# Two transformer layers with attention and routed mixture-of-experts feed-forward blocks

A Trainium2 kernel in raw Bass, and a series of changes to it. Each change is traced through the code, then its result is given.

The kernel runs two layers over 8 batches of 100 tokens, with one instruction stream per engine ordered only by named semaphores. Layer 0 scatters token rows by expert into `xg_dram`, then works through 20 tiles of 128 rows: the tensor engine transposes each tile into PSUM bank 6, the vector engine copies it to `xgT`, and `gate_up`, Silu, a product, a second transpose and `down` follow. Results go to `yg_dram` and are gathered back per batch for the second layer's cross attention. Layer 1 routes each token to one expert with a fixed capacity, scatters rows to `xe_dram`, and writes expert results to `ye_dram`. GPSIMD gathers those results into `z_sb`, and the vector engine adds them, weighted, to `x_sb` before `sync` stores the output.

## The inputs

The reference program's inputs, by name, type and shape:

~~~text
x: float32 [8, 100, 256]
ctx_1024: float32 [8, 361, 256]
L0_xattn_Wq: float32 [256, 256]
L0_xattn_bq: float32 [256]
L0_xattn_Wk: float32 [256, 256]
L0_xattn_bk: float32 [256]
L0_xattn_Wv: float32 [256, 256]
L0_xattn_bv: float32 [256]
L0_xattn_Wp: float32 [256, 256]
L0_xattn_bp: float32 [256]
L0_ffn_ln_gamma: float32 [256]
L0_ffn_ln_beta: float32 [256]
L0_ffn_router_w: float32 [8, 256]
L0_ffn_gate_up_w: float32 [8, 1536, 256]
L0_ffn_down_w: float32 [8, 256, 768]
L0_ffn_shared_gate_up_w: float32 [512, 256]
L0_ffn_shared_down_w: float32 [256, 256]
L1_xattn_W: float32 [256, 256]
L1_xattn_b: float32 [256]
L1_ffn_router_w: float32 [8, 256]
L1_ffn_w1: float32 [8, 256, 1024]
L1_ffn_b1: float32 [8, 1024]
L1_ffn_w2: float32 [8, 1024, 256]
L1_ffn_b2: float32 [8, 256]
~~~

## The kernel

This version passes the check below. Parts that the changes do not touch are left out, as marked.

~~~python
import math
from collections import namedtuple
from contextlib import ExitStack
import numpy as np
import concourse.bass as bass
from concourse import mybir
NB, TOK, C = 8, 100, 256
KEYS = 361
HEADS = 16
HD = C // HEADS
KC = 2
P = 128
NE = 8
KCH = 3
KR = -(-KEYS // KCH)
KLAST = KEYS - (KCH - 1) * KR
FF0 = 768
FFS = 256
GU = 2 * FF0
FC0 = FF0 // P
EW = KC * GU + FC0 * C
TOPK = 2
TILES = (TOPK * NB * TOK + NE * (P - 1)) // P
SLOTS = TILES * P
FF1 = 1024
FC1 = FF1 // P
CAP = math.ceil(1.5 * NB * TOK / NE)
HALF = CAP // 2
ROWS1 = NE * CAP + NB * TOK
HG = HEADS // KC
KV = P + HG
NT = NB * TOK
HT = NT // 2
SHARED_ORDER = (1, 0)
EPS = 1e-5
MOMENTS = 3
BANK = 512
CONST = [("ident", P), ("headmask", KC * KV), ("earlier", P), ("ones", P), ("expert_m", NB * NE),
         ("tile_edge", NE * (TILES // 2)), ("tile_no", TILES), ("cap_base", NB * NE), ("spare_row", NB), ("minus_half", 1),
         ("zero", C)]
CONST_AT = {}
# ... lines 42 to 45 left out
CONST_W = _at
def constants():
# ... lines 48 to 56 left out
    c["expert_m"][:] = np.tile(np.arange(NE) - NE, NB)
    c["tile_edge"][:] = np.tile(P * np.arange(TILES // 2), NE)
    c["tile_no"][:] = np.arange(TILES)
    c["cap_base"][:] = np.tile(CAP * np.arange(NE), NB)
    c["spare_row"][:] = NE * CAP + TOK * np.arange(NB)[None, :] + t[:, None]
    c["minus_half"][:] = -0.5
    return np.concatenate([c[n] for n, _ in CONST], axis=1)
def after(eng, sem, n):
    if isinstance(n, int) and n <= 0:
        return
    eng.wait_ge(sem, n)
def after_alone(eng, sem, n):
    after(eng, sem, n)
    if not isinstance(n, int):
        eng.nop(nofuse=True)
Beat = namedtuple("Beat", "n half pair")
def beat(j, k):
    return Beat(2 * j + k, k % 2, j + k // 2)
SEMS = """
x0_in x_in consts_in wk_in attn_w_in ctx_even ctx_odd small_in experts_in zeroed
moments0 rstd0 xn_ready xn_transposed xnT_ready
kq_done kq_biased kq_max kq_centered kq_exp v_done v_copied kq_sum kq_recip q_ready vr_ready
kv_done kvm_ready q_transposed qT_ready attn_done den_recip attn_scaled q_plus_bv o_ready o_transposed oT_ready
proj_done x_plus_bp x1_ready
moments1 rstd1 n1_ready moments2 rstd2 n2_ready scaled_by_gamma nrm_ready nrm_kept nrm_transposed nrmT_ready
zero_pad
logitsT_done logitsT_copied logits_done centred exponentials routing_step gap gap_exp both_hot rank_done rank_copied
tile_off slots_ready scattered
sh_up_done sh_silu sh_hid sh_down_done x1s_ready
xg_even xg_odd xg_transposed xgT_ready gu_done silu_done h_ready h_transposed hT_lo hT_hi down_done y_copied y_even y_odd
yg_even yg_odd wx_in ctx2_even ctx2_odd
comb1 x2_ready moments3 rstd3 xn3_ready xn3_transposed xn3T_ready
kT_done kT_ready vT_done vn_ready q1_done q1T_ready score_done score_max neg_max p_ready p_recip p_transposed pT_ready
av_done x3_ready moments4 rstd4 xn4_made xn4_ready xn4_transposed xn4T_ready
r_logitsT_done r_logitsT_copied r_logits_done r_centred r_exponentials r_hots r_rank_done
r_pick r_slots_ready r_scattered
w1_even w1_odd w2_even w2_odd xe_even xe_odd xe_transposed xeT_ready up1_done gelu_done down1_done yT_ready yT_transposed
y1_copied y1_even y1_odd z_first z_second out_ready out_stored
""".split()
Sems = namedtuple("Sems", SEMS)
def two_layers(nc, x_d, ctx_d, proj_w_d, bias_d, rows_d, routers_d, shared_w_d, experts_d, wx_d, bx_d,
               w1_d, b1_d, w2_d, b2_d, consts_d, out_d):
    f32, u32, i32 = mybir.dt.float32, mybir.dt.uint32, mybir.dt.int32
    ACT, ALU, AX = mybir.ActivationFunctionType, mybir.AluOpType, mybir.AxisListType
    ds = bass.ds
    ctx = ExitStack()
    with ctx:
        def sb(name, cols, dt=f32, rows=P):
            return ctx.enter_context(nc.sbuf_tensor(name, [rows, cols], dt))
        s = Sems(*[ctx.enter_context(nc.semaphore(n)) for n in SEMS])
        xg_dram = nc.dram_tensor("rows_by_slot0", (SLOTS, C), f32, kind="Internal").ap()
        yg_dram = nc.dram_tensor("results_by_slot0", (SLOTS, C), f32, kind="Internal").ap()
        xe_dram = nc.dram_tensor("rows_by_slot1", (ROWS1, C), f32, kind="Internal").ap()
        ye_dram = nc.dram_tensor("results_by_slot1", (NE * CAP, C), f32, kind="Internal").ap()
        wres = sb("wres", NE * EW)
        LATE = 2
        class Region:
            def __init__(self, lo, hi, over=wres):
                self.at, self.hi, self.over = lo, hi, over
            def take(self, cols, rows=P):
                ap = self.over[0:rows, self.at:self.at + cols]
                self.at += cols
                assert self.at <= self.hi
                return ap
# ... lines 121 to 128 left out
        vr = ra.take(KCH * KC * KV, KR)
        rc = Region(0, NE * EW)
        wx = rc.take(KC * C)
        bx = rc.take(KC)
        ctxT2 = [rc.take(KC * KEYS) for _ in range(2)]
        kT = [rc.take(KC * KEYS) for _ in range(2)]
        v_nat = rc.take(KCH * C, KR)
        q1T = rc.take(KC * TOK)
        xn3 = rc.take(C, TOK)
        xn3T = rc.take(KC * TOK)
        p_sb = rc.take(KCH * KR, TOK)
        pT = rc.take(KCH * TOK, KR)
        yg = [rc.take(TOPK * C, TOK) for _ in range(2)]
        xn4 = rc.take(C, TOK)
        w1 = [rc.take(KC * FF1) for _ in range(2)]
        w2 = [rc.take(FC1 * C) for _ in range(2)]
        xe = [rc.take(2 * C, HALF) for _ in range(2)]
        xeT = rc.take(KC * CAP)
        hidT = rc.take(FC1 * CAP)
        yT = rc.take(KC * CAP)
        y1 = [rc.take(2 * C, HALF) for _ in range(2)]
        z_sb = rc.take(NB * C, TOK)
        consts = sb("consts", CONST_W)
        def const(name, rows=P):
            at, w = CONST_AT[name]
            return consts[0:rows, at:at + w]
        x_sb = sb("x_sb", NB * C, rows=TOK)
        rows_sb = sb("rows_sb", NB * C, rows=TOK)
        rowsT = sb("rowsT", KC * NT)
        routers = sb("routers", 2 * KC * NE)
        b1 = sb("b1", NE * FC1)
        b2 = sb("b2", NE * KC)
        shared_w = sb("shared_w", KC * 2 * FFS + KC * C)
        sh_hT = sb("sh_hT", KC * NT)
        work = sb("work", 2 * C + KC * P + 3 * FF0 + 2 * C)
        rt = Region(0, work.shape[1], work)
        xg = [rt.take(C) for _ in range(2)]
# ... lines 166 to 213 left out
        psum = ctx.enter_context(nc.psum_tensor("psum", [P, 8 * BANK], f32))
        def bank(n, cols=BANK, rows=P, at=0):
            return psum[0:rows, n * BANK + at:n * BANK + at + cols]
        ident = const("ident")
        def split(ap, n):
            return ap.rearrange("p (n m) -> p n m", n=n)
        def each(ap, m):
            return ap.unsqueeze(2).to_broadcast([ap.shape[0], ap.shape[1], m])
        def row(t, n, w=C):
            return t[:, ds(n * w, w)]
        def ctx_half(b):
            return (s.ctx_even, s.ctx_odd)[b.half]
        def run_beats(eng, step):
            def peeled(t):
                step(*[beat(0, t - back) if 0 <= t - back < NB else None for back in range(4)])
            for t in range(3):
                peeled(t)
            with eng.Fori(0, (NB - 3) // 2, 1) as j:
                for k in range(3, 5):
                    step(*[beat(j, k - back) for back in range(4)])
            for t in range(NB - 1, NB + 3):
                peeled(t)
        block = ctx.enter_context(nc.Block())
        @block.sync
        def _(sp):
            def load_ctx(b):
                sp.dma_start(split(ctxT[b.half], KC)[:, :, 0:KEYS],
                             ctx_d[ds(b.n, 1)].rearrange("b p (k n) -> (b p) k n", k=KC)).then_inc(ctx_half(b), 16)
            def load_weights(lo, hi, sem):
                at = slice(lo * KC * C, hi * KC * C)
                sp.dma_start(proj_w[:, at], proj_w_d[:, at]).then_inc(sem, 16)
# ... lines 245 to 251 left out
            def load_expert(n):
                sp.dma_start(wres[:, ds(n * EW, EW)], experts_d[ds(n, 1)].rearrange("e p n -> (e p) n")).then_inc(s.experts_in, 16)
# ... lines 254 to 267 left out
            def load_rows0(i):
                half = (s.xg_even, s.xg_odd)[i.half]
                sp.dma_start(xg[i.half], xg_dram[ds(i.n * P, P), :]).then_inc(half, 16)
            after(sp, s.scattered, 16 * TOPK * NB)
            load_rows0(beat(0, 0))
# ... lines 273 to 281 left out
            def load_ctx2(b):
                sp.dma_start(split(ctxT2[b.half], KC), ctx_d[ds(b.n, 1)].rearrange("b p (k n) -> (b p) k n", k=KC)).then_inc((s.ctx2_even, s.ctx2_odd)[b.half], 16)
            load_ctx2(beat(0, 0))
            load_ctx2(beat(0, 1))
            def load_w1(e):
                sp.dma_start(w1[e.half], w1_d[ds(e.n, 1)].rearrange("e p n -> (e p) n")).then_inc((s.w1_even, s.w1_odd)[e.half], 16)
            def load_w2(e):
                sp.dma_start(w2[e.half], w2_d[ds(e.n, 1)].rearrange("e p n -> (e p) n")).then_inc((s.w2_even, s.w2_odd)[e.half], 16)
# ... lines 290 to 296 left out
            def load_rows1(e):
                sp.dma_start(split(xe[e.half], 2), xe_dram[ds(e.n * CAP, CAP), :].rearrange("(m p) c -> p m c", p=HALF)).then_inc((s.xe_even, s.xe_odd)[e.half], 16)
            after(sp, s.r_scattered, 16 * NB)
            load_rows1(beat(0, 0))
# ... lines 301 to 303 left out
                    e = beat(j, k)
                    after(sp, s.xe_transposed, e.n + 1)
                    load_rows1(beat(j, k + 2))
                    after(sp, s.up1_done, FC1 * (e.n + 1))
                    load_w1(beat(j, k + 2))
                    after(sp, s.down1_done, e.n + 1)
                    load_w2(beat(j, k + 2))
            for n in range(NB):
                after(sp, s.out_ready, n + 1)
                sp.dma_start(out_d[n, :, :], row(x_sb, n)).then_inc(s.out_stored, 16)
            sp.wait_ge(s.out_stored, 16 * NB)
        @block.gpsimd
        def _(pool):
            def tt(out, a, b, op):
                return nc.gpsimd.tensor_tensor(out, a, b, op)
            def inverse_deviation(kind, n, steps, rstd_sem):
                after(pool, steps, MOMENTS * (n + 1))
                tt(rstd[kind][:, :], ve[kind][:, :], const("minus_half", TOK), ALU.pow).then_inc(rstd_sem, 1)
            def beat_a(a, b, c, d):
                if c:
                    after(pool, s.x1_ready, c.n)
                    tt(xbp, row(x_sb, c.n), rows4[0:TOK, C:2 * C], ALU.add).then_inc(s.x_plus_bp, 1)
                if b:
                    after(pool, s.kq_recip, b.n + 1)
                    after(pool, s.q_transposed, b.n)
                    tt(split(q_sb, HEADS), split(kqe[0:TOK, 3 * C:4 * C], HEADS),
                       each(kq_r[0:TOK, 3 * HEADS:4 * HEADS], HD), ALU.mult).then_inc(s.q_ready, 1)
                    after(pool, s.o_ready, b.n)
                    pool.wait_ge(s.q_ready, b.n + 1)
                    tt(q_bv, q_sb, rows4[0:TOK, 0:C], ALU.add).then_inc(s.q_plus_bv, 1)
                if d:
                    inverse_deviation(2, d.n, s.moments2, s.rstd2)
                if a and a.n is not NB - 1:
                    inverse_deviation(0, a.n + 1, s.moments0, s.rstd0)
                if d:
                    after(pool, s.n2_ready, d.n + 1)
                    tt(n2, n2, rows4[0:TOK, 2 * C:3 * C], ALU.mult).then_inc(s.scaled_by_gamma, 1)
                    after(pool, s.nrmT_ready, d.n + 1)
                    pool.wait_ge(s.scaled_by_gamma, d.n + 1)
                    tt(nrm, n2, rows4[0:TOK, 3 * C:4 * C], ALU.add).then_inc(s.nrm_ready, 1)
                if a:
                    after(pool, s.kq_max, a.n + 1)
                    tt(split(kq, 4 * HEADS), split(kq, 4 * HEADS), each(kq_m[:, :], HD), ALU.subtract).then_inc(s.kq_centered, 1)
                if c:
                    inverse_deviation(1, c.n, s.moments1, s.rstd1)
            after(pool, s.consts_in, 16)
            inverse_deviation(0, 0, s.moments0, s.rstd0)
            zeros = const("zero")
            pool.dma_start(xg_dram.rearrange("(p s) c -> p s c", p=P),
                           zeros.unsqueeze(1).to_broadcast([P, SLOTS // P, C])).then_inc(s.zeroed, 16)
            pool.dma_start(xe_dram[0:NE * CAP, :].rearrange("(p s) c -> p s c", p=NE * CAP // 10),
                           zeros[0:NE * CAP // 10, :].unsqueeze(1).to_broadcast([NE * CAP // 10, 10, C])).then_inc(s.zeroed, 16)
            after(pool, s.x_in, 16)
            after(pool, s.attn_w_in, 16 * 4)
            run_beats(pool, beat_a)
            pool.wait_ge(s.zeroed, 32)
            pool.wait_ge(s.nrm_kept, NB)
            pool.wait_ge(s.slots_ready, 2)
            for n in range(NB):
                for k in range(TOPK):
                    nc.gpsimd.indirect_dma_start(
                        out=xg_dram, out_offset=bass.IndirectOffsetOnAxis(ap=slots0[:, k * NB + n:k * NB + n + 1], axis=0),
                        in_=rows_sb[:, n * C:(n + 1) * C], in_offset=None).then_inc(s.scattered, 16)
            after(pool, s.y_even, 16 * (TILES // 2 + 1))
            after(pool, s.y_odd, 16 * (TILES // 2 + 1))
            after(pool, s.down_done, TILES)
            for n in range(NB):
                b = beat(0, n)
                after(pool, s.x2_ready, n - 1)
                for k in range(TOPK):
                    nc.gpsimd.indirect_dma_start(
                        out=yg[b.half][:, k * C:(k + 1) * C], out_offset=None, in_=yg_dram,
                        in_offset=bass.IndirectOffsetOnAxis(ap=slots0[:, k * NB + n:k * NB + n + 1], axis=0)
                    ).then_inc((s.yg_even, s.yg_odd)[b.half], 16)
                inverse_deviation(3, n, s.moments3, s.rstd3)
                if n:
                    inverse_deviation(4, n - 1, s.moments4, s.rstd4)
            inverse_deviation(4, NB - 1, s.moments4, s.rstd4)
            pool.wait_ge(s.zeroed, 32)
            pool.wait_ge(s.xn4_ready, NB)
            pool.wait_ge(s.r_slots_ready, 2)
            for n in range(NB):
                nc.gpsimd.indirect_dma_start(
                    out=xe_dram, out_offset=bass.IndirectOffsetOnAxis(ap=slots1[:, n:n + 1], axis=0),
                    in_=rows_sb[:, n * C:(n + 1) * C], in_offset=None).then_inc(s.r_scattered, 16)
            after(pool, s.y1_even, 16 * (NE // 2 + 1))
            after(pool, s.y1_odd, 16 * (NE // 2 + 1))
            for n in range(NB):
                nc.gpsimd.indirect_dma_start(
                    out=z_sb[:, n * C:(n + 1) * C], out_offset=None, in_=ye_dram,
                    in_offset=bass.IndirectOffsetOnAxis(ap=slots1[:, NB + n:NB + n + 1], axis=0)
                ).then_inc((s.z_first, s.z_second)[n // (NB // 2)], 16)
        @block.scalar
        def _(act):
            def copy(out, in_):
                return nc.scalar.copy(out, in_)
            act.dma_start(x_sb[:, 0:C], x_d[:, 0:C]).then_inc(s.x0_in, 16)
            act.dma_start(consts[:, :], consts_d).then_inc(s.consts_in, 16)
            act.dma_start(x_sb[:, C:], x_d[:, C:]).then_inc(s.x_in, 16)
            for counted in (s.nrmT_ready, s.xn4T_ready):
                act.sem_inc(counted, 1)
            for counted in (s.y_even, s.y_odd, s.y1_even, s.y1_odd):
                act.sem_inc(counted, 16)
            def beat_a(a, b, c, d):
                if a:
                    after(act, s.xn_transposed, a.n + 1)
                    after(act, s.kq_done, a.n)
# ... lines 411 to 426 left out
                if d:
                    after(act, s.nrm_ready, d.n + 1)
                    copy(row(rows_sb, d.n), nrm).then_inc(s.nrm_kept, 1)
                    after(act, s.nrm_transposed, d.n + 1)
                    copy(split(rowsT[:, :], KC)[:, :, ds(d.n * TOK, TOK)], split(bank(4, KC * TOK), KC)).then_inc(s.nrmT_ready, 1)
# ... lines 432 to 442 left out
            act.wait_ge(s.gap, 1)
            nc.scalar.activation(tb["egap"][:, :], tb["gap"][:, :], ACT.Exp).then_inc(s.gap_exp, 1)
            act.wait_ge(s.nrm_kept, NB)
            for m, h in enumerate(SHARED_ORDER):
# ... lines 447 to 450 left out
            def tile(i, last):
                for j3 in range(3):
                    after(act, s.gu_done, 3 * i.n + j3 + 1)
                    after(act, s.h_ready, 3 * i.n + j3 - 2)
                    nc.scalar.activation(sg[:, j3 * C:(j3 + 1) * C], bank(j3, C), ACT.Silu).then_inc(s.silu_done, 1)
                if last:
                    result(last)
                after(act, s.h_transposed, 2 * i.n + 2)
                after(act, s.down_done, i.n)
                copy(hT[:, FF0 // 2:], bank(4, FF0 // 2)).then_inc(s.hT_hi, 1)
            def result(i):
                stored = (s.y_even, s.y_odd)[i.half]
                after(act, s.down_done, i.n + 1)
                after(act, stored, 16 * (i.pair + 1))
                copy(y_sb[i.half], bank(5, C)).then_inc(s.y_copied, 1)
                act.wait_ge(s.y_copied, i.n + 1)
                act.dma_start(yg_dram[ds(i.n * P, P), :], y_sb[i.half]).then_inc(stored, 16)
# ... lines 468 to 517 left out
            def expert(e, last):
                for j8 in range(FC1):
                    after(act, s.up1_done, FC1 * e.n + j8 + 1)
                    after(act, s.down1_done, e.n)
                    nc.scalar.activation(hidT[:, j8 * CAP:(j8 + 1) * CAP], bank(j8 % 3, CAP), ACT.Gelu,
                                         bias=b1[:, ds(e.n * FC1 + j8, 1)]).then_inc(s.gelu_done, 1)
                if last:
                    result1(last)
            def result1(e):
                stored = (s.y1_even, s.y1_odd)[e.half]
                after(act, s.yT_transposed, e.n + 1)
                after(act, stored, 16 * (e.pair + 1))
                copy(y1[e.half], bank(6, 2 * C, HALF)).then_inc(s.y1_copied, 1)
                act.wait_ge(s.y1_copied, e.n + 1)
                act.dma_start(ye_dram[ds(e.n * CAP, CAP), :].rearrange("(m p) c -> p m c", p=HALF),
                              split(y1[e.half], 2)).then_inc(stored, 16)
# ... lines 534 to 540 left out
        def _(dve):
            def tt(out, a, b, op):
                return nc.vector.tensor_tensor(out, a, b, op)
            def reduce(out, in_, op):
                return nc.vector.tensor_reduce(out, in_, AX.X, op)
            def moments(kind, b, src, steps):
                nc.vector.bn_stats(bn[kind][:, :], src).then_inc(steps, 1)
                after_alone(dve, steps, MOMENTS * b.n + 1)
                nc.vector.bn_aggr(mv[kind][:, :], bn[kind][:, :]).then_inc(steps, 1)
                dve.wait_ge(steps, MOMENTS * b.n + 2)
                nc.vector.tensor_scalar(ve[kind][:, :], mv[kind][:, 1:2], EPS, None, ALU.add).then_inc(steps, 1)
            def normalise(kind, b, out, src, rstd_sem):
                dve.wait_ge(rstd_sem, b.n + 1)
                return nc.vector.tensor_scalar(out, src, mv[kind][:, 0:1], rstd[kind][:, :], ALU.subtract, ALU.mult)
            def first_norm_moments(b):
                moments(0, b, row(x_sb, b.n), s.moments0)
            def first_norm(b):
                after(dve, s.xn_transposed, b.n)
                normalise(0, b, xn, row(x_sb, b.n), s.rstd0).then_inc(s.xn_ready, 1)
            for t in ctxT:
                nc.vector.memset(split(t, KC)[:, :, KEYS:KCH * KR], 0.0).then_inc(s.zero_pad, 1)
# ... lines 562 to 570 left out
            def beat_a(a, b, c, d):
# ... lines 572 to 600 left out
                if d:
                    normalise(1, d, n1, row(x_sb, d.n), s.rstd1).then_inc(s.n1_ready, 1)
                    dve.wait_ge(s.n1_ready, d.n + 1)
                    moments(2, d, n1, s.moments2)
                if nxt:
                    first_norm_moments(nxt)
                if b:
                    after(dve, s.kv_done, b.n + 1)
                    tt(kvm, bank(6, KC * KV), const("headmask"), ALU.mult).then_inc(s.kvm_ready, 1)
                if d:
                    after(dve, s.nrm_ready, d.n)
# ... lines 612 to 617 left out
                if c:
                    after(dve, s.proj_done, c.n + 1)
                    after(dve, s.x_plus_bp, c.n + 1)
                    if a:
                        after(dve, s.v_copied, a.n + 1)
                    tt(row(x_sb, c.n), bank(3, C, TOK, at=C), xbp, ALU.add).then_inc(s.x1_ready, 1)
                    after_alone(dve, s.x1_ready, c.n + 1)
                    moments(1, c, row(x_sb, c.n), s.moments1)
# ... lines 626 to 629 left out
            def then(ins):
                steps[0] += 1
                ins.then_inc(s.routing_step, 1)
                dve.wait_ge(s.routing_step, steps[0])
            def by_token(n):
                return split(be[n][:, :], NB)
            def probabilities(logits_sem, centred, exponentials):
                after(dve, logits_sem, 1)
                logits = split(bank(2, NB * NE, TOK), NB)
                then(reduce(tb["max"][:, :], logits, ALU.max))
                tt(by_token("cent"), logits, each(tb["max"][:, :], NE), ALU.subtract).then_inc(centred, 1)
                after(dve, exponentials, 1)
                then(reduce(tb["sum"][:, :], by_token("exp"), ALU.add))
                then(nc.vector.reciprocal(tb["rec"][:, :], tb["sum"][:, :]))
                then(tt(by_token("probs"), by_token("exp"), each(tb["rec"][:, :], NE), ALU.mult))
            expert_m = split(const("expert_m", TOK), NB)
            def first_largest(src, top, hot):
                then(reduce(tb[top][:, :], by_token(src), ALU.max))
                then(tt(by_token("eq"), by_token(src), each(tb[top][:, :], NE), ALU.is_equal))
                then(tt(by_token("eqm"), by_token("eq"), expert_m, ALU.mult))
                then(reduce(tb["idx"][:, :], by_token("eqm"), ALU.min))
                then(tt(by_token(hot), expert_m, each(tb["idx"][:, :], NE), ALU.is_equal))
# ... lines 652 to 655 left out
            tt(hots[:, 0:NB * NE], be["hot1"][:, :], be["hot2"][:, :], ALU.add).then_inc(s.both_hot, 1)
            tt(tb["gap"][:, :], tb["top2"][:, :], tb["top1"][:, :], ALU.subtract).then_inc(s.gap, 1)
            after(dve, s.gap_exp, 1)
            then(nc.vector.tensor_scalar(tb["gden"][:, :], tb["egap"][:, :], 1.0, None, ALU.add))
            then(nc.vector.reciprocal(tb["g1"][:, :], tb["gden"][:, :]))
            then(tt(tb["g2"][:, :], tb["egap"][:, :], tb["g1"][:, :], ALU.mult))
            after(dve, s.rank_done, 1)
            nc.vector.tensor_copy(rank[:, :], bank(3, (NB + 1) * NE)).then_inc(s.rank_copied, 1)
            dve.wait_ge(s.rank_copied, 1)
            then(tt(split(over_edge[:, :], NE), each(rank[:, NB * NE:], TILES // 2), split(const("tile_edge"), NE), ALU.is_gt))
            then(reduce(tiles_n[:, :], split(over_edge[:, :], NE), ALU.add))
            then(nc.vector.tensor_tensor_scan(tiles_scan[:, :], tiles_n[:, :], zero8[:, :], 0.0, ALU.add, ALU.add))
            then(tt(first_tile[:, :], tiles_scan[:, :], tiles_n[:, :], ALU.subtract))
            then(nc.vector.tensor_scalar(base_row[:, :], first_tile[:, :], float(P), None, ALU.mult))
            then(tt(by_token("rows"), split(rank[0:TOK, 0:NB * NE], NB),
                    base_row[0:TOK, :].unsqueeze(1).to_broadcast([TOK, NB, NE]), ALU.add))
            for k, (hot, pick, slot) in enumerate((("hot1", "pick1", "slot1"), ("hot2", "pick2", "slot2"))):
                then(tt(be[pick][:, :], be["rows"][:, :], be[hot][:, :], ALU.mult))
                then(reduce(tb[slot][:, :], by_token(pick), ALU.add))
                nc.vector.tensor_copy(slots0[:, k * NB:(k + 1) * NB], tb[slot][:, :]).then_inc(s.slots_ready, 1)
            then(tt(split(tile_cmp[:, :], TILES), each(const("tile_no", 1), NE),
                    tiles_scan[0:1, :].unsqueeze(1).to_broadcast([1, TILES, NE]), ALU.is_ge))
            then(reduce(tile_expert[:, :], split(tile_cmp[:, :], TILES), ALU.add))
            nc.vector.tensor_scalar(tile_off[:, :], tile_expert[:, :], float(NE - 1), float(EW), ALU.min, ALU.mult).then_inc(s.tile_off, 1)
            for m, h in enumerate(SHARED_ORDER):
                for g in range(KC):
                    after(dve, s.sh_silu, KC * m + g + 1)
                    tt(sh_hT[:, g * NT + h * HT:g * NT + (h + 1) * HT], sh_sg[:, g * HT:(g + 1) * HT],
                       bank(4 * h + 2 * g + 1, HT), ALU.mult).then_inc(s.sh_hid, 1)
            for n in range(NB):
                after(dve, s.sh_down_done, n + 1)
                tt(row(x_sb, n), bank(n % 4, C, TOK), row(x_sb, n), ALU.add).then_inc(s.x1s_ready, 1)
            def next_rows(i):
                after(dve, s.xg_transposed, i.n + 1)
                after(dve, s.gu_done, 3 * i.n)
                nc.vector.tensor_copy(xgT, bank(6, KC * P)).then_inc(s.xgT_ready, 1)
            def tile(i, nxt):
                after(dve, s.h_transposed, 2 * i.n)
                for j3 in range(3):
                    after(dve, s.silu_done, 3 * i.n + j3 + 1)
                    tt(h_sb[:, j3 * C:(j3 + 1) * C], sg[:, j3 * C:(j3 + 1) * C], bank(j3, C, at=C), ALU.mult).then_inc(s.h_ready, 1)
                if nxt:
                    next_rows(nxt)
                after(dve, s.h_transposed, 2 * i.n + 1)
                after(dve, s.down_done, i.n)
                nc.vector.tensor_copy(hT[:, 0:FF0 // 2], bank(3, FF0 // 2)).then_inc(s.hT_lo, 1)
            next_rows(beat(0, 0))
            tile(beat(0, 0), beat(0, 1))
            with dve.Fori(0, TILES // 2 - 1, 1) as j:
                for k in range(1, 3):
                    tile(beat(j, k), beat(j, k + 1))
            tile(beat(0, TILES - 1), None)
            def beat_c(a, b, c, nxt):
                if b:
                    after(dve, s.score_done, b.n + 1)
                    reduce(p_max[:, :], bank(6, KEYS, TOK), ALU.max).then_inc(s.score_max, 1)
                    dve.wait_ge(s.score_max, b.n + 1)
                    nc.vector.tensor_scalar(p_neg[:, :], p_max[:, :], -1.0 / math.sqrt(C), None, ALU.mult).then_inc(s.neg_max, 1)
                if nxt:
                    gathered = (s.yg_even, s.yg_odd)[nxt.half]
                    after(dve, gathered, 32 * (nxt.pair + 1))
                    after(dve, s.x1s_ready, NB)
                    y = yg[nxt.half]
                    nc.vector.scalar_tensor_tensor(row(x_sb, nxt.n), y[:, 0:C], tb["g1"][:, ds(nxt.n, 1)], row(x_sb, nxt.n),
                                                   ALU.mult, ALU.add).then_inc(s.comb1, 1)
                    dve.wait_ge(s.comb1, nxt.n + 1)
                    nc.vector.scalar_tensor_tensor(row(x_sb, nxt.n), y[:, C:2 * C], tb["g2"][:, ds(nxt.n, 1)], row(x_sb, nxt.n),
                                                   ALU.mult, ALU.add).then_inc(s.x2_ready, 1)
                    after_alone(dve, s.x2_ready, nxt.n + 1)
                    moments(3, nxt, row(x_sb, nxt.n), s.moments3)
                if a:
                    after(dve, s.vT_done, a.n + 1)
# ... lines 728 to 730 left out
                    nc.vector.tensor_copy(v_nat[0:KLAST, full:], bank(2, C, KLAST, at=full)).then_inc(s.vn_ready, 1)
                if nxt:
                    after(dve, s.xn3_transposed, nxt.n)
                    normalise(3, nxt, xn3, row(x_sb, nxt.n), s.rstd3).then_inc(s.xn3_ready, 1)
                if b:
                    after(dve, s.p_ready, b.n + 1)
                    nc.vector.reciprocal(p_rec[:, :], p_sum[:, :]).then_inc(s.p_recip, 1)
                    dve.wait_ge(s.p_recip, b.n + 1)
                    after(dve, s.av_done, b.n + 1)
                    nc.vector.scalar_tensor_tensor(row(x_sb, b.n), bank(7, C, TOK), p_rec[:, :], row(x_sb, b.n),
                                                   ALU.mult, ALU.add).then_inc(s.x3_ready, 1)
                    after_alone(dve, s.x3_ready, b.n + 1)
                    moments(4, b, row(x_sb, b.n), s.moments4)
                    after(dve, s.xn4_transposed, b.n)
                    normalise(4, b, xn4, row(x_sb, b.n), s.rstd4).then_inc(s.xn4_made, 1)
                    dve.wait_ge(s.xn4_made, b.n + 1)
                    nc.vector.tensor_copy(row(rows_sb, b.n), xn4).then_inc(s.xn4_ready, 1)
            beat_c(beat(0, 0), None, None, beat(0, 0))
            beat_c(beat(0, 1), beat(0, 0), None, beat(0, 1))
# ... lines 750 to 755 left out
            nc.vector.tensor_copy(hots[:, 0:NB * NE], be["hot1"][:, :]).then_inc(s.r_hots, 1)
            then(tt(be["pick2"][:, :], be["hot1"][:, :], const("cap_base", TOK), ALU.mult))
            then(reduce(tb["base"][:, :], by_token("pick2"), ALU.add))
            after(dve, s.r_rank_done, 1)
            tt(be["pick1"][:, :], be["hot1"][:, :], bank(3, NB * NE, TOK), ALU.mult).then_inc(s.r_pick, 1)
            dve.wait_ge(s.r_pick, 1)
            then(reduce(tb["pos"][:, :], by_token("pick1"), ALU.add))
            then(nc.vector.tensor_scalar(tb["kept"][:, :], tb["pos"][:, :], float(CAP), None, ALU.is_lt))
            then(tt(tb["raw"][:, :], tb["base"][:, :], tb["pos"][:, :], ALU.add))
            then(tt(tb["rel"][:, :], tb["raw"][:, :], const("spare_row", TOK), ALU.subtract))
            then(tt(tb["relk"][:, :], tb["rel"][:, :], tb["kept"][:, :], ALU.mult))
            tt(slots1[:, 0:NB], tb["relk"][:, :], const("spare_row", TOK), ALU.add).then_inc(s.r_slots_ready, 1)
            nc.vector.scalar_tensor_tensor(slots1[:, NB:], tb["pos"][:, :], float(CAP - 1), tb["base"][:, :],
                                           ALU.min, ALU.add).then_inc(s.r_slots_ready, 1)
            then(tt(tb["w"][:, :], tb["top1"][:, :], tb["kept"][:, :], ALU.mult))
            def next_rows1(e):
                after(dve, s.xe_transposed, e.n + 1)
                after(dve, s.up1_done, FC1 * e.n)
                nc.vector.tensor_copy(xeT, bank(5, KC * CAP)).then_inc(s.xeT_ready, 1)
            def down1(e):
                after(dve, s.down1_done, e.n + 1)
                for g in range(KC):
                    nc.vector.tensor_scalar(yT[:, g * CAP:(g + 1) * CAP], bank(3 + g, CAP), b2[:, ds(e.n * KC + g, 1)], None,
                                            ALU.add).then_inc(s.yT_ready, 1)
            dve.wait_ge(s.small_in, 16 * 4)
            next_rows1(beat(0, 0))
            with dve.Fori(0, NE - 1, 1) as j:
                e, nxt = Beat(j, 0, 0), Beat(j + 1, 0, 0)
                next_rows1(nxt)
                down1(e)
            down1(beat(0, NE - 1))
            for n in range(NB):
                after(dve, (s.z_first, s.z_second)[n // (NB // 2)], 16 * (NB // 2))
                nc.vector.scalar_tensor_tensor(row(x_sb, n), z_sb[:, n * C:(n + 1) * C], tb["w"][:, n:n + 1], row(x_sb, n),
                                               ALU.mult, ALU.add).then_inc(s.out_ready, 1)
        @block.tensor
        def _(pe):
            mm, tr = nc.tensor.matmul, nc.tensor.transpose
            def weight(n, k):
                return proj_w[:, (n * KC + k) * C:(n * KC + k + 1) * C]
            def keys(half, k, c):
                return split(ctxT[half], KC)[:, k, c * KR:(c + 1) * KR]
            def transpose_rows(bank_no, src, rows=TOK):
                for g in range(KC):
                    last = tr(bank(bank_no, rows, at=g * rows), src[:, g * P:(g + 1) * P], ident[0:rows, 0:rows])
                return last
            pe.wait_ge(s.zero_pad, 5)
            pe.wait_ge(s.wk_in, 16)
            def values(a, c3):
                for k in range(KC):
                    last = mm(bank(2, C, KR, at=c3 * C), keys(a.half, k, c3), weight(2, k), start=k == 0, stop=k == KC - 1)
                return last
            def beat_a(a, b, c, d):
                if a:
                    after(pe, ctx_half(a), 16 * (a.pair + 1))
                    after(pe, s.kq_biased, a.n)
                    for c3 in range(KCH):
# ... lines 813 to 815 left out
                    if isinstance(a.n, int):
                        after(pe, s.attn_w_in, 16 * 4)
                        after(pe, s.consts_in, 16)
                        if a.n >= 4:
                            after(pe, s.nrmT_ready, a.n - 2)
# ... lines 821 to 879 left out
            def ranks(done):
                for n in range(NB):
                    mm(bank(3, (NB - n) * NE, at=(n + 1) * NE), const("ones", TOK),
                       hots[:, n * NE:(n + 1) * NE].unsqueeze(1).to_broadcast([TOK, NB - n, NE]),
                       start=n == 0, stop=False, skip_group_check=True)
                last = mm(bank(3, (NB + 1) * NE), const("earlier", TOK), hots[:, :], start=False, stop=True, skip_group_check=True)
                last.then_inc(done, 1)
# ... lines 887 to 889 left out
            def shared_up(h):
                for g in range(KC):
                    for part in range(2):
                        o = bank(4 * h + 2 * g + part, HT)
                        for k in range(KC):
                            at = k * 2 * FFS + part * FFS + g * P
                            last = mm(o, shared_w[:, at:at + P], rowsT[:, k * NT + h * HT:k * NT + (h + 1) * HT], start=k == 0, stop=k == KC - 1)
                    last.then_inc(s.sh_up_done, 1)
# ... lines 898 to 902 left out
            for n in range(NB):
# ... lines 904 to 908 left out
                last.then_inc(s.sh_down_done, 1)
            def rows_in(i):
                after(pe, (s.xg_even, s.xg_odd)[i.half], 16 * (i.pair + 1))
                after(pe, s.xgT_ready, i.n)
                transpose_rows(6, xg[i.half], P).then_inc(s.xg_transposed, 1)
            def gate_up(i):
                off = pe.value_load(tile_off[0:1, ds(i.n, 1)], min_val=0, max_val=(NE - 1) * EW)
                after(pe, s.xgT_ready, i.n + 1)
                for j3 in range(3):
                    after(pe, s.h_ready, 3 * i.n + j3 - 2)
                    for k in range(KC):
                        last = mm(bank(j3), xgT[:, k * P:(k + 1) * P], wres[:, ds(off + (k * GU + j3 * BANK), BANK)], start=k == 0, stop=k == KC - 1)
                    last.then_inc(s.gu_done, 1)
                return off
            def down(i):
                off = pe.value_load(tile_off[0:1, ds(i.n, 1)], min_val=0, max_val=(NE - 1) * EW)
                after(pe, s.hT_lo, i.n + 1)
                after(pe, s.hT_hi, i.n + 1)
                for k in range(FC0):
                    last = mm(bank(5, C), hT[:, k * P:(k + 1) * P], wres[:, ds(off + (KC * GU + k * C), C)], start=k == 0, stop=k == FC0 - 1)
                last.then_inc(s.down_done, 1)
            def transpose_hidden(i):
                for half in range(2):
                    after(pe, (s.hT_lo, s.hT_hi)[half], i.n)
                    for m in range(FC0 // 2):
                        k = half * (FC0 // 2) + m
                        after(pe, s.h_ready, 3 * i.n + k // 2 + 1)
                        last = tr(bank(3 + half, P, at=m * P), h_sb[:, k * P:(k + 1) * P], ident)
                    last.then_inc(s.h_transposed, 1)
            after(pe, s.tile_off, 1)
            after(pe, s.experts_in, 16 * NE)
            after(pe, s.x1s_ready, NB)
            rows_in(beat(0, 0))
            gate_up(beat(0, 0))
            rows_in(beat(0, 1))
            transpose_hidden(beat(0, 0))
            with pe.Fori(0, TILES // 2 - 1, 1) as j:
                for k in range(1, 3):
                    gate_up(beat(j, k))
                    rows_in(beat(j, k + 1))
                    down(beat(j, k - 1))
                    transpose_hidden(beat(j, k))
            gate_up(beat(0, TILES - 1))
            down(beat(0, TILES - 2))
            transpose_hidden(beat(0, TILES - 1))
            down(beat(0, TILES - 1))
            after(pe, s.wx_in, 32)
            def beat_c(a, b, c):
                if b:
                    after(pe, s.xn3_ready, b.n + 1)
                    after(pe, s.xn4T_ready, b.n)
                    transpose_rows(4, xn3).then_inc(s.xn3_transposed, 1)
                if a:
                    after(pe, (s.ctx2_even, s.ctx2_odd)[a.half], 16 * (a.pair + 1))
                    after(pe, s.kT_ready, KC * a.n)
                    for g in range(KC):
                        for k in range(KC):
                            last = mm(bank(g, KEYS), wx[:, k * C + g * P:k * C + (g + 1) * P], ctxT2[a.half][:, k * KEYS:(k + 1) * KEYS],
# ... lines 967 to 1021 left out
            def rows_in1(e):
                after(pe, (s.xe_even, s.xe_odd)[e.half], 16 * (e.pair + 1))
                after(pe, s.xeT_ready, e.n)
                for k in range(KC):
                    for m in range(2):
                        last = tr(bank(5, HALF, at=k * CAP + m * HALF), xe[e.half][:, m * C + k * P:m * C + (k + 1) * P], ident[0:HALF, 0:HALF])
                last.then_inc(s.xe_transposed, 1)
            def rows_out1(e):
                after(pe, s.yT_ready, KC * (e.n + 1))
                for m in range(2):
                    for g in range(KC):
                        last = tr(bank(6, P, HALF, at=m * C + g * P), yT[:, g * CAP + m * HALF:g * CAP + (m + 1) * HALF], ident)
                last.then_inc(s.yT_transposed, 1)
            def expert(e, last_e, nxt):
                after(pe, (s.w1_even, s.w1_odd)[e.half], 16 * (e.pair + 1))
                after(pe, s.xeT_ready, e.n + 1)
# ... lines 1038 to 1063 left out
def _chunks(w):
    k, n = w.shape
    return w.reshape(k // P, P, n).transpose(1, 0, 2).reshape(P, -1)
def kernel(**inputs):
# ... lines 1068 to 1074 left out
    wide = lambda rows: _np.tile(_np.concatenate([a[n] for n in rows])[None, :], (P, 1))
# ... lines 1076 to 1094 left out
    args = [nc.dram_tensor("in_" + k, v.shape, _mybir.dt.from_np(v.dtype), kind="ExternalInput").ap() for k, v in arrays.items()]
    out = nc.dram_tensor("out_0", (NB, TOK, C), _mybir.dt.float32, kind="ExternalOutput").ap()
# ... lines 1097 to 1100 left out
~~~

## The check

Each version is built for the chip and then run in the instruction-level simulator with its race detector on. The run must end, and the outputs must be finite and agree with the reference within bounds. A version can fail by a data race (a PSUM bank conflict among them), a semaphore race, a deadlock, NaN or inf, wrong values, a read of memory that it has not written, or a refusal by the build. The simulator fills memory that was never written with NaN and refuses most reads of bytes that still belong to an earlier tile.

## Change 1, to the kernel above

~~~diff
--- before.py
+++ after.py
@@ -91,7 +91,7 @@
 r_logitsT_done r_logitsT_copied r_logits_done r_centred r_exponentials r_hots r_rank_done
 r_pick r_slots_ready r_scattered
 w1_even w1_odd w2_even w2_odd xe_even xe_odd xe_transposed xeT_ready up1_done gelu_done down1_done yT_ready yT_transposed
-y1_copied y1_even y1_odd z_first z_second out_ready out_stored
+y1_copied y1_even y1_odd z_even z_odd out_ready out_stored
 """.split()
 Sems = namedtuple("Sems", SEMS)
 def two_layers(nc, x_d, ctx_d, proj_w_d, bias_d, rows_d, routers_d, shared_w_d, experts_d, wx_d, bx_d,
@@ -389,10 +389,11 @@
             after(pool, s.y1_even, 16 * (NE // 2 + 1))
             after(pool, s.y1_odd, 16 * (NE // 2 + 1))
             for n in range(NB):
+                b = beat(0, n)
                 nc.gpsimd.indirect_dma_start(
                     out=z_sb[:, n * C:(n + 1) * C], out_offset=None, in_=ye_dram,
                     in_offset=bass.IndirectOffsetOnAxis(ap=slots1[:, NB + n:NB + n + 1], axis=0)
-                ).then_inc((s.z_first, s.z_second)[n // (NB // 2)], 16)
+                ).then_inc((s.z_even, s.z_odd)[b.half], 16)
         @block.scalar
         def _(act):
             def copy(out, in_):
@@ -785,7 +786,8 @@
                 down1(e)
             down1(beat(0, NE - 1))
             for n in range(NB):
-                after(dve, (s.z_first, s.z_second)[n // (NB // 2)], 16 * (NB // 2))
+                b = beat(0, n)
+                after(dve, (s.z_even, s.z_odd)[b.half], 16 * (b.pair + 1))
                 nc.vector.scalar_tensor_tensor(row(x_sb, n), z_sb[:, n * C:(n + 1) * C], tb["w"][:, n:n + 1], row(x_sb, n),
                                                ALU.mult, ALU.add).then_inc(s.out_ready, 1)
         @block.tensor
~~~

The change renames `z_first` and `z_second` to `z_even` and `z_odd`, alternates the final gathers between them by parity of `n`, and makes each combine wait for `16 * (b.pair + 1)`. Two things are to be checked: whether that count can be reached only once gather `n` has fully landed in `z_sb`, and whether gather and combine pick the same semaphore for every `n`.

`beat(0, n)` gives half `n % 2` and pair `n // 2`. With `NB` = 8, gathers 0, 2, 4 and 6 each add 16 to `z_even`, and combine 0 waits for `16 * (b.pair + 1)` = 16. The GPSIMD loop has no wait between its eight `indirect_dma_start` calls, so gathers 0 and 2 can be in flight together.

The Trainium skill's DMA page states that the 16 of a DMA issued from GPSIMD is sixteen separate +1 writes from engines that finish independently, and that two DMAs in flight on one semaphore can fill each other's count. Eight engines that have posted for both gather 0 and gather 2 bring `z_even` to 16 while the other eight have landed nothing of gather 0. Combine 0 then reads `z_sb[:, 0:C]` too early. Counts 32 and 48 are equally ambiguous; only 64, the total, is not.

Gather and combine both index with `b.half` from the same `beat(0, n)`, so they choose the same semaphore for every `n`. That place holds; the count at the first is a semaphore race.

Verdict: it fails with a semaphore race.

Result: the version failed with a semaphore race.

~~~text
SemaphoreRace: DVE (I-2214) waits for semaphore $244 z_even >= 16, which can be met by Pool (I-601) (incremented it to 16) and also by Pool (I-619) (incremented it to 64): on hardware the wait may pass after either.
~~~

## Change 2, to the kernel above

~~~diff
--- before.py
+++ after.py
@@ -91,7 +91,7 @@
 r_logitsT_done r_logitsT_copied r_logits_done r_centred r_exponentials r_hots r_rank_done
 r_pick r_slots_ready r_scattered
 w1_even w1_odd w2_even w2_odd xe_even xe_odd xe_transposed xeT_ready up1_done gelu_done down1_done yT_ready yT_transposed
-y1_copied y1_even y1_odd z_first z_second out_ready out_stored
+y1_copied y1_even y1_odd z_even z_odd out_ready out_stored
 """.split()
 Sems = namedtuple("Sems", SEMS)
 def two_layers(nc, x_d, ctx_d, proj_w_d, bias_d, rows_d, routers_d, shared_w_d, experts_d, wx_d, bx_d,
@@ -147,7 +147,7 @@
         hidT = rc.take(FC1 * CAP)
         yT = rc.take(KC * CAP)
         y1 = [rc.take(2 * C, HALF) for _ in range(2)]
-        z_sb = rc.take(NB * C, TOK)
+        z_sb = [rc.take(C, TOK) for _ in range(2)]
         consts = sb("consts", CONST_W)
         def const(name, rows=P):
             at, w = CONST_AT[name]
@@ -316,6 +316,12 @@
         def _(pool):
             def tt(out, a, b, op):
                 return nc.gpsimd.tensor_tensor(out, a, b, op)
+            after(pool, s.consts_in, 16)
+            zeros = const("zero")
+            pool.dma_start(xg_dram.rearrange("(p s) c -> p s c", p=P),
+                           zeros.unsqueeze(1).to_broadcast([P, SLOTS // P, C])).then_inc(s.zeroed, 16)
+            pool.dma_start(xe_dram[0:NE * CAP, :].rearrange("(p s) c -> p s c", p=NE * CAP // 10),
+                           zeros[0:NE * CAP // 10, :].unsqueeze(1).to_broadcast([NE * CAP // 10, 10, C])).then_inc(s.zeroed, 16)
             def inverse_deviation(kind, n, steps, rstd_sem):
                 after(pool, steps, MOMENTS * (n + 1))
                 tt(rstd[kind][:, :], ve[kind][:, :], const("minus_half", TOK), ALU.pow).then_inc(rstd_sem, 1)
@@ -348,11 +354,6 @@
                     inverse_deviation(1, c.n, s.moments1, s.rstd1)
             after(pool, s.consts_in, 16)
             inverse_deviation(0, 0, s.moments0, s.rstd0)
-            zeros = const("zero")
-            pool.dma_start(xg_dram.rearrange("(p s) c -> p s c", p=P),
-                           zeros.unsqueeze(1).to_broadcast([P, SLOTS // P, C])).then_inc(s.zeroed, 16)
-            pool.dma_start(xe_dram[0:NE * CAP, :].rearrange("(p s) c -> p s c", p=NE * CAP // 10),
-                           zeros[0:NE * CAP // 10, :].unsqueeze(1).to_broadcast([NE * CAP // 10, 10, C])).then_inc(s.zeroed, 16)
             after(pool, s.x_in, 16)
             after(pool, s.attn_w_in, 16 * 4)
             run_beats(pool, beat_a)
@@ -389,10 +390,12 @@
             after(pool, s.y1_even, 16 * (NE // 2 + 1))
             after(pool, s.y1_odd, 16 * (NE // 2 + 1))
             for n in range(NB):
+                b = beat(0, n)
+                after(pool, s.out_ready, n - 1)
                 nc.gpsimd.indirect_dma_start(
-                    out=z_sb[:, n * C:(n + 1) * C], out_offset=None, in_=ye_dram,
+                    out=z_sb[b.half], out_offset=None, in_=ye_dram,
                     in_offset=bass.IndirectOffsetOnAxis(ap=slots1[:, NB + n:NB + n + 1], axis=0)
-                ).then_inc((s.z_first, s.z_second)[n // (NB // 2)], 16)
+                ).then_inc((s.z_even, s.z_odd)[b.half], 16)
         @block.scalar
         def _(act):
             def copy(out, in_):
@@ -694,11 +697,11 @@
                 for j3 in range(3):
                     after(dve, s.silu_done, 3 * i.n + j3 + 1)
                     tt(h_sb[:, j3 * C:(j3 + 1) * C], sg[:, j3 * C:(j3 + 1) * C], bank(j3, C, at=C), ALU.mult).then_inc(s.h_ready, 1)
-                if nxt:
-                    next_rows(nxt)
                 after(dve, s.h_transposed, 2 * i.n + 1)
                 after(dve, s.down_done, i.n)
                 nc.vector.tensor_copy(hT[:, 0:FF0 // 2], bank(3, FF0 // 2)).then_inc(s.hT_lo, 1)
+                if nxt:
+                    next_rows(nxt)
             next_rows(beat(0, 0))
             tile(beat(0, 0), beat(0, 1))
             with dve.Fori(0, TILES // 2 - 1, 1) as j:
@@ -785,8 +788,9 @@
                 down1(e)
             down1(beat(0, NE - 1))
             for n in range(NB):
-                after(dve, (s.z_first, s.z_second)[n // (NB // 2)], 16 * (NB // 2))
-                nc.vector.scalar_tensor_tensor(row(x_sb, n), z_sb[:, n * C:(n + 1) * C], tb["w"][:, n:n + 1], row(x_sb, n),
+                b = beat(0, n)
+                after(dve, (s.z_even, s.z_odd)[b.half], 16 * (b.pair + 1))
+                nc.vector.scalar_tensor_tensor(row(x_sb, n), z_sb[b.half], tb["w"][:, n:n + 1], row(x_sb, n),
                                                ALU.mult, ALU.add).then_inc(s.out_ready, 1)
         @block.tensor
         def _(pe):
@@ -940,14 +944,14 @@
             after(pe, s.x1s_ready, NB)
             rows_in(beat(0, 0))
             gate_up(beat(0, 0))
+            transpose_hidden(beat(0, 0))
             rows_in(beat(0, 1))
-            transpose_hidden(beat(0, 0))
             with pe.Fori(0, TILES // 2 - 1, 1) as j:
                 for k in range(1, 3):
                     gate_up(beat(j, k))
-                    rows_in(beat(j, k + 1))
                     down(beat(j, k - 1))
                     transpose_hidden(beat(j, k))
+                    rows_in(beat(j, k + 1))
             gate_up(beat(0, TILES - 1))
             down(beat(0, TILES - 2))
             transpose_hidden(beat(0, TILES - 1))
~~~

The change cuts `z_sb` to two alternating buffers with parity semaphores, issues the zeroing DMAs earlier, and moves `rows_in` and `next_rows` to the end of each tile's work. Two things are to be checked: whether `s.out_ready` at `n - 1` keeps each gather off a `z_sb` half still being read, and whether the new `rows_in` and `next_rows` order leaves every wait between `pe` and `dve` satisfiable.

Gather `n` writes `z_sb[b.half]`, with half `n % 2`, behind `after(pool, s.out_ready, n - 1)`. Each final combine adds one to `out_ready` on the vector engine's strict FIFO queue. For `n` = 0 and 1 no wait is emitted and each half is unused. From `n` = 2, count `n - 1` means combine `n - 2`, the previous reader of that half, has finished. Combine `n - 2` had itself waited for `16 * (b.pair + 1)`, so only one gather at a time adds to each parity semaphore.

After `transpose_hidden(i)`, `pe` issues `rows_in(i+1)`, which needs `xgT_ready` at i+1, already given by `next_rows(i)`. `dve` copies `hT` once `h_transposed` is 2i+1 and `down_done` is i; both come from work that `pe` issues before that `rows_in`. `next_rows(i+1)` then finds `xg_transposed` at i+2 and `gu_done` at 3i+3, and raises `xgT_ready` to i+2 for `gate_up(i+1)`. Twenty calls serve 20 tiles.

The zeroing DMAs still follow `consts_in` and precede `pool.wait_ge(s.zeroed, 32)`.

Verdict: it passes the check.

Result: the version passed the check.

## Change 3, on top of change 2

~~~diff
--- before.py
+++ after.py
@@ -700,8 +700,6 @@
                 after(dve, s.h_transposed, 2 * i.n + 1)
                 after(dve, s.down_done, i.n)
                 nc.vector.tensor_copy(hT[:, 0:FF0 // 2], bank(3, FF0 // 2)).then_inc(s.hT_lo, 1)
-                if nxt:
-                    next_rows(nxt)
             next_rows(beat(0, 0))
             tile(beat(0, 0), beat(0, 1))
             with dve.Fori(0, TILES // 2 - 1, 1) as j:
~~~

The change removes the `next_rows(nxt)` call at the end of the vector engine's `tile`, leaving the call before the first tile. Two things are to be checked: whether `xgT` holds tile `i`'s own transposed rows whenever `gate_up(i)` reads it, and whether `s.xgT_ready` reaches every count that `gate_up` and `rows_in` wait for.

The printed write of `xgT` is the `tensor_copy` in `next_rows`, and its one remaining call is `next_rows(beat(0, 0))`. `gate_up` waits for `after(pe, s.xgT_ready, i.n + 1)` before its matmuls, so tile 0 reads its own rows at count 1. Tile 1 must see 2 before reading, so no stale `xgT` is consumed.

That same copy is what raises `xgT_ready`, once, to 1. `rows_in(beat(0, 1))` needs only 1 and runs, taking `xg_transposed` to 2. The first `gate_up(beat(j, k))` is tile 1 and needs `xgT_ready` at 2. No later vector instruction adds to it.

The other engines close up behind `pe`. `gu_done` stands at 3 after tile 0, and `act` needs 4 for tile 1's Silu. `silu_done` therefore stays at 3, while `dve`, having finished tile 0's `hT` copy, needs 4 for tile 1's first product. `sync` and GPSIMD wait on work behind these three. The run deadlocks.

Verdict: it deadlocks.

Result: the version deadlocked.

~~~text
DeadlockException: Deadlock detected!
simulate(): machine quiescent with 6 timeline(s) still parked — deadlock:
  The program has branches, so an instruction said to be still to come may never run.
  Core 0: PE is stuck at I-3827 (FusedRegOps, just before kernel.py:922): xgT_ready (Sem174) is 1 and must be >= 2. Everything found on this core that adds to it has run; DVE I-1819 (TensorCopy, kernel.py:694) is the last in program order.
  Core 0: DVE is stuck at I-1845 (TensorTensor, kernel.py:546): silu_done (Sem176) is 3 and must be >= 4. ACT I-843 (Activation, kernel.py:458) would add 1, but comes 1 instruction after I-841, where ACT is stuck; 8 more instructions would add to it.
[cut]
~~~

## Change 4, to the kernel above

~~~diff
--- before.py
+++ after.py
@@ -694,8 +694,6 @@
                 for j3 in range(3):
                     after(dve, s.silu_done, 3 * i.n + j3 + 1)
                     tt(h_sb[:, j3 * C:(j3 + 1) * C], sg[:, j3 * C:(j3 + 1) * C], bank(j3, C, at=C), ALU.mult).then_inc(s.h_ready, 1)
-                if nxt:
-                    next_rows(nxt)
                 after(dve, s.h_transposed, 2 * i.n + 1)
                 after(dve, s.down_done, i.n)
                 nc.vector.tensor_copy(hT[:, 0:FF0 // 2], bank(3, FF0 // 2)).then_inc(s.hT_lo, 1)
~~~

The change removes the `next_rows(nxt)` call that stood between the `h_sb` products and the `hT` copy in the vector engine's `tile`. Two things are to be checked: whether `s.xgT_ready` is raised as often as `rows_in` and `gate_up` require, and whether bank 6 is copied to `xgT` for each tile before `rows_in` overwrites it.

`TILES` is 20, and `gate_up(i)` waits for `after(pe, s.xgT_ready, i.n + 1)`, so the counts required run from 1 to 20. `rows_in(i)` requires `i.n`. The printed increment of `xgT_ready` sits in `next_rows`, and with the call gone from `tile` the only caller left is `next_rows(beat(0, 0))`, giving a total of 1.

On `pe`, `rows_in(beat(0, 0))`, `gate_up(beat(0, 0))`, `rows_in(beat(0, 1))` and `transpose_hidden(beat(0, 0))` all pass with that 1. The loop's first `gate_up` is tile 1 and needs 2. `act` waits for `gu_done` at 4 with three increments made; `dve` completes tile 0, then waits for `silu_done` at 4 with three made. Nothing pending on `dve` raises `xgT_ready`, so the engines stop.

Bank 6 at that moment holds tile 1's transposed rows, never copied to `xgT`. They are not overwritten: `rows_in` for tile 2 stands behind the blocked `gate_up` and itself needs count 2. The failure is the deadlock, not lost data.

Verdict: it deadlocks.

Result: the version deadlocked.

~~~text
DeadlockException: Deadlock detected!
simulate(): machine quiescent with 6 timeline(s) still parked — deadlock:
  The program has branches, so an instruction said to be still to come may never run.
  Core 0: PE is stuck at I-3820 (FusedRegOps, just before kernel.py:918): xgT_ready (Sem174) is 1 and must be >= 2. Everything found on this core that adds to it has run; DVE I-1812 (TensorCopy, kernel.py:691) is the last in program order.
  Core 0: ACT is stuck at I-834 (RegisterAlu, just before kernel.py:455): gu_done (Sem175) is 3 and must be >= 4. PE I-2740 (Matmult, kernel.py:918) would add 1, but comes 4 instructions after I-3820, where PE is stuck; 8 more instructions would add to it.
[cut]
~~~
